# Layer-normed cross-attention, then a block-quantised gated feed-forward, in float32

A Trainium2 kernel in raw Bass, and a series of changes to it. Each change is traced through the code, then its result is given.

`attention` and then `feed_forward` each process T = 32 tiles of 128 rows, and the rows between them pass through the DRAM tensor `x1_dram`. Each part first prepares its weights in a block of its own: the tensor engine transposes them and, for all but `Wk` and `Wv`, the scalar engine writes a float32r high part and the vector engine writes the remainder as a low part. The main blocks run software pipelines: the tensor, scalar and vector engines unroll the first and last iterations in Python and run the middle ones in `Fori`. The gpsimd engine computes the reciprocal standard deviation, and the sync engine loads tiles into ring buffers (`xin` with 6 slots, `x1` with 4) and stores results. Within a block, order between engines comes from counting semaphores; `valid` drops tiles outside 0 to 31, and `reached` drops waits whose Python count is not positive.

## The inputs

The reference program's inputs, by name, type and shape:

~~~text
x: float32 [2, 2048, 512]
ctx_1024: float32 [2, 77, 512]
L0_xattn_Wq: float32 [512, 512]
L0_xattn_bq: float32 [512]
L0_xattn_Wk: float32 [512, 512]
L0_xattn_bk: float32 [512]
L0_xattn_Wv: float32 [512, 512]
L0_xattn_bv: float32 [512]
L0_xattn_Wo: float32 [512, 512]
L0_xattn_bo: float32 [512]
L0_ffn_w_gate: float32 [1408, 512]
L0_ffn_w_up: float32 [1408, 512]
L0_ffn_w_down: float32 [512, 1408]
~~~

## The kernel

This version passes the check below. Parts that the changes do not touch are left out, as marked.

~~~python
from contextlib import ExitStack
import concourse.bass as bass
from concourse import mybir
F32 = mybir.dt.float32
F32R = mybir.dt.float32r
BF16 = mybir.dt.bfloat16
I32 = mybir.dt.int32
ACT = mybir.ActivationFunctionType
ALU = mybir.AluOpType
AX = mybir.AxisListType
P = 128
B, SEQ, E = 2, 2048, 512
CTX = 77
HEADS, HD = 16, 32
FF = 1408
EC = E // P
FC = FF // P
T = B * SEQ // P
TB = SEQ // P
SCALE = float(HD) ** -0.5
LN_EPS = 1e-5
MASKED = -1.0e30
S_BANKS = 3
S_HEADS = 6
S_PARTS = [(0, 0, 4), (1, 4, 6), (1, 6, 8), (2, 8, 12), (3, 12, 16)]
HALF_HEADS = HEADS // 2
HALF_ROWS = HALF_HEADS * CTX
PV_CHUNKS = -(-HALF_ROWS // P)
VW = HD + 1
def pv_chunk(k):
    lo, hi = k * P, min((k + 1) * P, HALF_ROWS)
    return hi - lo, lo // CTX, (hi - 1) // CTX
PV_HEADS = max(pv_chunk(k)[2] - pv_chunk(k)[1] + 1 for k in range(PV_CHUNKS))
BLK = 16
QMAX = 6.0
TINY = 1e-12
TIES_DOWN = 1.0 - 2.0 ** -23
EXP_MASK = 0x7F800000
HALF_BIT = 0x00400000
ULP_SHIFT = 2.0 ** 22
ULP_FLOOR = 1.5 * ULP_SHIFT
GU_N = 352
GU = FF // GU_N
HQ_GROUPS = [(0, 4), (4, 8), (8, FC)]
def valid(t):
    return not isinstance(t, int) or 0 <= t < T
def reached(value):
    return not isinstance(value, int) or value > 0
def bcast(ap, n):
    return ap.unsqueeze(2).to_broadcast([ap.shape[0], ap.shape[1], n])
def blocks(ap):
    return ap.rearrange("p (b k) -> p b k", k=BLK)
class Quant:
    def __init__(self, ctx, nc, name, n):
        nb = n // BLK
        self.n, self.nb = n, nb
        sb = lambda s, shape: ctx.enter_context(nc.sbuf_tensor(f"{name}_{s}", shape, F32))
        sem = lambda s: ctx.enter_context(nc.semaphore(f"{name}_{s}"))
# ... lines 59 to 65 left out
    def normalise(self, v, src, done, n=None):
# ... lines 67 to 71 left out
        v.tensor_scalar(self.scale[:, 0:nb], self.amax[:, 0:nb], QMAX * TINY, 1.0 / QMAX,
                        ALU.max, ALU.mult).then_inc(self.scale_ready, 1)
        v.wait_ge(self.scale_ready, done)
        v.reciprocal(self.inv[:, 0:nb], self.scale[:, 0:nb]).then_inc(self.inv_ready, 1)
        v.wait_ge(self.inv_ready, done)
        v.tensor_scalar(self.ninv[:, 0:nb], self.inv[:, 0:nb], -TIES_DOWN, None,
                        ALU.mult).then_inc(self.ninv_ready, 1)
        v.wait_ge(self.ninv_ready, done)
        v.tensor_tensor(blocks(self.z[:, 0:n]), blocks(src), bcast(self.ninv[:, 0:nb], BLK),
                        ALU.mult).then_inc(self.z_ready, 1)
    def shift(self, s, done, n=None):
        n = n or self.n
        s.wait_ge(self.z_ready, done)
        s.activation(self.magic[:, 0:n], self.z[:, 0:n], ACT.Copy, scale=ULP_SHIFT).then_inc(self.shifted_ready, 1)
    def round(self, v, done, n=None):
# ... lines 87 to 92 left out
        v.scalar_tensor_tensor(out=z, in0=magic, scalar=ULP_FLOOR, in1=z,
                               op0=ALU.max, op1=ALU.add).then_inc(self.sum_ready, 1)
        v.wait_ge(self.sum_ready, done)
        v.scalar_tensor_tensor(out=z, in0=magic, scalar=ULP_FLOOR, in1=z,
                               op0=ALU.max, op1=ALU.subtract).then_inc(self.grid_ready, 1)
        v.wait_ge(self.grid_ready, done)
    def rescale(self, v, out, n=None):
        n = n or self.n
        return v.tensor_tensor(blocks(out), blocks(self.z[:, 0:n]), bcast(self.scale[:, 0:n // BLK], BLK), ALU.mult)
def split_matmuls(pe, out, pairs, rhs_slice=None):
    n = len(pairs)
# ... lines 104 to 109 left out
def attention(nc, x, ctx_in, Wq, bq, Wk, bk, Wv, bv, Wo, bo, x1_dram):
    with ExitStack() as ctx:
        sb = lambda name, shape, dt=F32: ctx.enter_context(nc.sbuf_tensor(name, shape, dt))
        sem = lambda name: ctx.enter_context(nc.semaphore(name))
# ... lines 114 to 117 left out
        half_neg = sb("half_neg", [P, 1])
        eps = sb("eps", [P, 1])
        wqh, wql = sb("wqh", [P, EC, E], F32R), sb("wql", [P, EC, E], F32R)
        woh, wol = sb("woh", [P, EC, E], F32R), sb("wol", [P, EC, E], F32R)
# ... lines 122 to 126 left out
        with ExitStack() as sctx:
            ssb = lambda name, shape, dt=F32: sctx.enter_context(nc.sbuf_tensor(name, shape, dt))
            sps = lambda name, shape, dt=F32: sctx.enter_context(nc.psum_tensor(name, shape, dt))
            ssem = lambda name: sctx.enter_context(nc.semaphore(name))
# ... lines 131 to 150 left out
            def _(sp):
                sp.dma_start(cin[:], ctx_in.rearrange("b s d -> s b d")).then_inc(in_loaded, 16)
                for i, row in enumerate((bv, bo)):
                    sp.dma_start(brow[:, i, :], row.rearrange("(a n) -> a n", a=1)).then_inc(in_loaded, 16)
                for i, row in enumerate((bq, bk)):
                    sp.dma_start(bias_nat[:, i, :], row.rearrange("(c p) -> c p", p=P)).then_inc(in_loaded, 16)
                for i, w in enumerate((Wk, Wv, Wq, Wo)):
                    sp.dma_start(w_nat[i][:], w.rearrange("(c p) d -> p c d", p=P)).then_inc(w_loaded[i], 16)
                sp.wait_ge(v_ready, B)
                sp.wait_ge(zeroed, 2)
                placed = 0
                for b in range(B):
                    for half in range(2):
                        for k in range(PV_CHUNKS):
                            rows, h0, h1 = pv_chunk(k)
                            for h in range(h0, h1 + 1):
                                lo = max(h * CTX, k * P)
                                hi = min((h + 1) * CTX, k * P + rows)
                                sp.dma_start(
                                    vbd[lo - k * P:hi - k * P, b, half * PV_CHUNKS + k, (h - h0) * VW:(h - h0 + 1) * VW],
                                    vext[lo - h * CTX:hi - h * CTX, b, half * HALF_HEADS + h, :],
                                ).then_inc(v_placed, 16)
                                placed += 1
                sp.wait_ge(v_placed, 16 * placed)
            @block.gpsimd
            def _(pool):
                pool.memset(ident[:], 0.0).then_inc(ident_zero, 1)
                pool.memset(mask[:], 0.0).then_inc(ident_zero, 1)
                pool.wait_ge(ident_zero, 2)
                pool.affine_select(out=ident[:], in_=ident[:], compare_op=ALU.not_equal, fill=1.0, base=0,
                                   pattern=[[-1, P]], channel_multiplier=1).then_inc(ident_ready, 1)
                pool.affine_select(out=mask[:, 0, :], in_=mask[:, 0, :], compare_op=ALU.is_ge, fill=MASKED, base=0,
                                   pattern=[[-1, CTX]], channel_multiplier=1).then_inc(const_ready, 1)
                pool.memset(ones[:], 1.0).then_inc(const_ready, 1)
                pool.memset(half_neg[:], -0.5).then_inc(const_ready, 1)
                pool.memset(eps[:], LN_EPS)
                pool.memset(vext[:, :, :, HD:VW], 1.0).then_inc(const_ready, 1)
                pool.memset(kbd[:], 0.0).then_inc(zeroed, 1)
                pool.memset(vbd[:], 0.0).then_inc(zeroed, 1)
            @block.tensor
            def _(pe):
                pe.wait_ge(ident_ready, 1)
                pe.wait_ge(in_loaded, 16 * 5)
                for b in range(B):
                    for c in range(EC):
                        pe.transpose(kp[:, b, c * P:c * P + CTX], cin[:, b, c * P:(c + 1) * P], ident[0:CTX, 0:CTX])
                for i in range(2):
                    last = pe.transpose(vp[:, 0, 8 * i:8 * i + EC], bias_nat[:, i, :], ident[0:EC, 0:EC])
                last.then_inc(small_done, 1)
                pe.wait_ge(const_ready, 4)
                pe.matmul(vp[:, 1, :], ones[:], brow[:, 1, :], start=True, stop=True).then_inc(bo_done, 1)
                for i in range(4):
                    pe.wait_ge(w_loaded[i], 16)
                    for d in range(EC):
                        n = i * EC + d
                        if n >= 4:
                            pe.wait_ge(wth_ready, n - 3)
                            if n >= 12:
                                pe.wait_ge(wtl_ready, n - 11)
                        for c in range(EC):
                            last = pe.transpose(tp[:, d, c * P:(c + 1) * P], w_nat[i][:, c, d * P:(d + 1) * P], ident[:])
                        last.then_inc(wt_done, 1)
                    if i == 1:
                        pe.wait_ge(small_ready, 3)
                        pe.wait_ge(bo_ready, 1)
                        pe.wait_ge(wth_ready, 2 * EC)
                        for c in range(EC):
                            for d in range(EC):
                                last = pe.matmul(kp[:, c // 2, (c % 2) * 256:(c % 2) * 256 + B * CTX],
                                                 wkt[:, d, c * P:(c + 1) * P],
                                                 ctxT[:, d, :, :].rearrange("p b s -> p (b s)"),
                                                 start=(d == 0), stop=(d == EC - 1))
                        last.then_inc(k_done, 1)
                        for b in range(B):
                            for d in range(EC):
                                pe.matmul(vp[0:CTX, b, :], ctxT[:, d, b, :], wvt[:, d, :], start=(d == 0), stop=False)
                            pe.matmul(vp[0:CTX, b, :], ones[:, 0:CTX], brow[:, 0, :], start=False,
                                      stop=True).then_inc(v_done, 1)
            @block.scalar
            def _(act):
                for n in range(4 * EC):
                    act.wait_ge(wt_done, n + 1)
                    dst = (wkt, wvt, wqh, woh)[n // EC]
                    act.activation(dst[:, n % EC, :], tp[:, n % EC, :], ACT.Copy).then_inc(wth_ready, 1)
                    if n == 2 * EC - 1:
                        act.wait_ge(k_done, 1)
                        act.wait_ge(zeroed, 1)
                        act.wait_ge(small_ready, 3)
                        for b in range(B):
                            for c in range(EC):
                                for i in range(4):
                                    r = slice(i * HD, (i + 1) * HD)
                                    o = (c % 2) * 256 + b * CTX
                                    last = act.activation(kbd[r, b, c, i * CTX:(i + 1) * CTX],
                                                          kp[r, c // 2, o:o + CTX], ACT.Identity,
                                                          bias=bkc[r, c:c + 1], scale=1.0)
                        last.then_inc(k_ready, 1)
                        act.wait_ge(const_ready, 4)
                        for b in range(B):
                            act.wait_ge(v_done, b + 1)
                            act.activation(vext[:, b, :, 0:HD], vp[0:CTX, b, :].rearrange("s (h d) -> s h d", d=HD),
                                           ACT.Copy).then_inc(v_ready, 1)
            @block.vector
            def _(dve):
                dve.wait_ge(ident_ready, 1)
                dve.tensor_copy(ident16[:], ident[:])
                dve.wait_ge(small_done, 1)
                dve.tensor_copy(ctxT[:].rearrange("p c b s -> p b c s"),
                                kp[:].rearrange("p b (c s) -> p b c s", s=P)[:, :, :, 0:CTX]).then_inc(small_ready, 1)
                dve.tensor_copy(bqc[:], vp[:, 0, 0:EC]).then_inc(small_ready, 1)
                dve.tensor_copy(bkc[:], vp[:, 0, 8:8 + EC]).then_inc(small_ready, 1)
                dve.wait_ge(bo_done, 1)
                dve.tensor_copy(bo_all[:], vp[:, 1, :]).then_inc(bo_ready, 1)
                for n in range(2 * EC, 4 * EC):
                    dve.wait_ge(wth_ready, n + 1)
                    hi, lo = ((wqh, wql), (woh, wol))[n // EC - 2]
                    dve.tensor_tensor(lo[:, n % EC, :], tp[:, n % EC, :], hi[:, n % EC, :].bitcast(F32),
                                      ALU.subtract).then_inc(wtl_ready, 1)
        RING = 6
        xin = sb("xin", [P, RING, E])
        stats = sb("stats", [P, 6])
        mv = sb("mv", [P, 2])
        veps = sb("veps", [P, 1])
        rstd = sb("rstd", [P, 1])
        xn = sb("xn", [P, E])
        xnh, xnl = sb("xnh", [P, EC, P], F32R), sb("xnl", [P, EC, P], F32R)
        qt = sb("qt", [P, EC, P])
        smax = sb("smax", [P, HEADS])
        nsmax = sb("nsmax", [P, HEADS])
        probs = sb("probs", [P, HEADS * CTX])
        probsT = sb("probsT", [P, 2 * PV_CHUNKS, P])
        rsum = sb("rsum", [P, HEADS])
        att = sb("att", [P, E])
        ath, atl = sb("ath", [P, EC, P], F32R), sb("atl", [P, EC, P], F32R)
        x1 = sb("x1", [P, 2, E])
        ps = lambda name, shape: ctx.enter_context(nc.psum_tensor(name, shape, F32))
        xn_ps = ps("xn_ps", [P, 512])
        q_ps = ps("q_ps", [P, EC, P])
        s_ps = ps("s_ps", [P, S_BANKS, 512])
        o_ps = ps("o_ps", [P, 2, 512])
        w_ps = ps("w_ps", [P, 512])
        x_loaded = sem("x_loaded")
        stats_ready, mv_ready, veps_ready, rstd_ready, xn_ready = (sem(n) for n in (
            "stats_ready", "mv_ready", "veps_ready", "rstd_ready", "xn_ready"))
        xb_ready = sem("xb_ready")
        xnT_done, xnh_ready, xnl_ready = sem("xnT_done"), sem("xnh_ready"), sem("xnl_ready")
        q_done, q_ready = sem("q_done"), sem("q_ready")
        s_done, smax_ready, nsmax_ready, probs_ready = (sem(n) for n in ("s_done", "smax_ready", "nsmax_ready", "probs_ready"))
        pT_done, pT_ready = sem("pT_done"), sem("pT_ready")
        pv_done, rsum_ready, att_ready = sem("pv_done"), sem("rsum_ready"), sem("att_ready")
        atT_done, ath_ready, atl_ready = sem("atT_done"), sem("ath_ready"), sem("atl_ready")
        wo_done, x1_ready, x1_stored = sem("wo_done"), sem("x1_ready"), sem("x1_stored")
        x_t = x.rearrange("b (t p) d -> (b t) p d", p=P)
        x1_t = x1_dram.rearrange("(t p) d -> t p d", p=P)
        FIRST, LAST = -2, T + 1
        LOOP_FROM, LOOP_TO = 3, T - 2
        block = ctx.enter_context(nc.Block())
        @block.sync
        def _(sp):
            def load(t):
                if reached(t):
                    sp.wait_ge(x_loaded, 16 * t)
                sp.dma_start(xin[:, t % RING, :], x_t[t]).then_inc(x_loaded, 16)
            def store(t):
                sp.wait_ge(x1_ready, t + 1)
                if reached(t):
                    sp.wait_ge(x1_stored, 16 * t)
                sp.dma_start(x1_t[t], x1[:, t % 2, :]).then_inc(x1_stored, 16)
            for t in range(RING):
                load(t)
            for t in range(T - RING):
                store(t)
                load(t + RING)
            for t in range(T - RING, T):
                store(t)
            sp.wait_ge(x1_stored, 16 * T)
        @block.gpsimd
        def _(pool):
            def tile(t):
                pool.wait_ge(mv_ready, t + 1)
                if reached(t):
                    pool.wait_ge(rstd_ready, t)
                pool.tensor_tensor(veps[:], mv[:, 1:2], eps[:], ALU.add).then_inc(veps_ready, 1)
                pool.wait_ge(veps_ready, t + 1)
                pool.tensor_tensor(rstd[:], veps[:], half_neg[:], ALU.pow).then_inc(rstd_ready, 1)
                pool.wait_ge(xn_ready, t + 1)
                pool.tensor_tensor(xin[:, t % RING, :], xin[:, t % RING, :], bo_all[:], ALU.add).then_inc(xb_ready, 1)
            with pool.Fori(0, T) as t:
                tile(t)
        @block.tensor
        def _(pe):
            def project_q(a, chunks):
                if chunks[0] == 0:
                    pe.wait_ge(xnh_ready, a + 1)
                    pe.wait_ge(xnl_ready, a + 1)
                    if reached(a):
                        pe.wait_ge(q_ready, a)
                for m in chunks:
                    cols = slice(m * P, (m + 1) * P)
                    last = split_matmuls(pe, q_ps[:, m, :], [
                        (wqh[:, d, cols], wql[:, d, cols], xnh[:, d, :], xnl[:, d, :]) for d in range(EC)])
                if chunks[-1] == EC - 1:
                    last.then_inc(q_done, 1)
            def transpose_att(t):
                pe.wait_ge(att_ready, 2 * (t + 1))
                if reached(t):
                    pe.wait_ge(x1_ready, t)
                for c in range(EC):
                    last = pe.transpose(w_ps[:, c * P:(c + 1) * P], att[:, c * P:(c + 1) * P], ident[:])
                last.then_inc(atT_done, 1)
            def transpose_probs(t):
                pe.wait_ge(probs_ready, S_BANKS * (t + 1))
                for i in range(2 * PV_CHUNKS):
                    half, k = divmod(i, PV_CHUNKS)
                    rows = pv_chunk(k)[0]
                    at = half * HALF_ROWS + k * P
                    last = pe.transpose(s_ps[0:rows, i // 4, (i % 4) * P:(i % 4 + 1) * P], probs[:, at:at + rows], ident[:])
                    if i % 4 == 3 or i == 2 * PV_CHUNKS - 1:
                        last.then_inc(pT_done, 1)
            def transpose_xn(t):
                pe.wait_ge(xn_ready, t + 1)
                if reached(t):
                    pe.wait_ge(xnl_ready, t)
                for c in range(EC):
                    last = pe.transpose(xn_ps[:, c * P:(c + 1) * P], xn[:, c * P:(c + 1) * P], ident[:])
                last.then_inc(xnT_done, 1)
            def project_out(t):
                pe.wait_ge(ath_ready, t + 1)
                pe.wait_ge(atl_ready, t + 1)
# ... lines 380 to 409 left out
            def iteration(a):
# ... lines 411 to 424 left out
                if valid(a - 1):
                    probs_v(a - 1)
            for a in range(FIRST, LOOP_FROM):
                iteration(a)
            with pe.Fori(LOOP_FROM, LOOP_TO) as a:
                iteration(a)
            for a in range(LOOP_TO, LAST + 1):
                iteration(a)
        @block.scalar
        def _(act):
# ... lines 435 to 463 left out
            def iteration(a):
# ... lines 465 to 470 left out
                if valid(a):
                    exps(a)
            for a in range(FIRST, LOOP_FROM):
                iteration(a)
            with act.Fori(LOOP_FROM, LOOP_TO) as a:
                iteration(a)
            for a in range(LOOP_TO, LAST + 1):
                iteration(a)
        @block.vector
        def _(dve):
# ... lines 481 to 486 left out
            def q_bias(t):
                dve.wait_ge(q_done, t + 1)
                if reached(t):
                    dve.wait_ge(s_done, S_BANKS * t)
                dve.tensor_tensor(qt[:], q_ps[:], bcast(bqc[:], P), ALU.add).then_inc(q_ready, 1)
            def xn_low(t):
                dve.wait_ge(xnh_ready, t + 1)
                dve.tensor_tensor(xnl[:].rearrange("p c k -> p (c k)"), xn_ps[:],
                                  xnh[:].rearrange("p c k -> p (c k)").bitcast(F32), ALU.subtract).then_inc(xnl_ready, 1)
            def residual(t):
                dve.wait_ge(wo_done, t + 1)
                dve.wait_ge(xb_ready, t + 1)
                if reached(t - 1):
                    dve.wait_ge(x1_stored, 16 * (t - 1))
                dve.tensor_tensor(x1[:, t % 2, :], w_ps[:], xin[:, t % RING, :], ALU.add).then_inc(x1_ready, 1)
            def score_max(t):
                if reached(t):
                    dve.wait_ge(probs_ready, S_BANKS * t)
                for bank in range(S_BANKS):
# ... lines 506 to 510 left out
                    dve.wait_ge(smax_ready, S_BANKS * t + bank + 1)
                    dve.tensor_scalar(nsmax[:, h0:h1], smax[:, h0:h1], -SCALE, None, ALU.mult).then_inc(nsmax_ready, 1)
            def normalise_att(t):
                if reached(t):
                    dve.wait_ge(atT_done, t)
                for half in range(2):
# ... lines 517 to 521 left out
                    dve.tensor_tensor(att[:, half * 256:(half + 1) * 256].rearrange("p (h d) -> p h d", d=HD),
                                      o[:, :, 0:HD], bcast(rsum[:, heads], HD), ALU.mult).then_inc(att_ready, 1)
            def layer_norm(t):
                xt = xin[:, t % RING, :]
                dve.wait_ge(x_loaded, 16 * (t + 1))
                dve.bn_stats(stats[:], xt).then_inc(stats_ready, 1)
                dve.wait_ge(stats_ready, 1)
                dve.wait_ge(stats_ready, t + 1)
                dve.bn_aggr(mv[:], stats[:]).then_inc(mv_ready, 1)
                dve.wait_ge(rstd_ready, t + 1)
                if reached(t):
                    dve.wait_ge(xnT_done, t)
                dve.tensor_scalar(xn[:], xt, mv[:, 0:1], rstd[:, 0:1], ALU.subtract, ALU.mult).then_inc(xn_ready, 1)
            def iteration(a):
                if valid(a - 2):
# ... lines 537 to 547 left out
                if valid(a + 2):
                    layer_norm(a + 2)
            for a in range(FIRST, LOOP_FROM):
                iteration(a)
            with dve.Fori(LOOP_FROM, LOOP_TO) as a:
                iteration(a)
            for a in range(LOOP_TO, LAST + 1):
                iteration(a)
def feed_forward(nc, x1_dram, w_gate, w_up, w_down, out):
    with ExitStack() as ctx:
        sb = lambda name, shape, dt=F32: ctx.enter_context(nc.sbuf_tensor(name, shape, dt))
        sem = lambda name: ctx.enter_context(nc.semaphore(name))
        ident = sb("f_ident", [P, P])
        half_neg = sb("f_half_neg", [P, 1])
        eps = sb("f_eps", [P, 1])
        wgh, wgl = sb("wgh", [P, EC, FF], F32R), sb("wgl", [P, EC, FF], F32R)
        wuh, wul = sb("wuh", [P, EC, FF], F32R), sb("wul", [P, EC, FF], F32R)
        wdh, wdl = sb("wdh", [P, FC, E], F32R), sb("wdl", [P, FC, E], F32R)
        with ExitStack() as sctx:
            ssb = lambda name, shape, dt=F32: sctx.enter_context(nc.sbuf_tensor(name, shape, dt))
            ssem = lambda name: sctx.enter_context(nc.semaphore(name))
# ... lines 569 to 571 left out
            w_ps = [sctx.enter_context(nc.psum_tensor(f"wt_ps{i}", [P, 4, P], F32)) for i in range(2)]
# ... lines 573 to 580 left out
            wd_t = w_down.rearrange("(r p) f -> r p f", p=P)
            down_pieces = [(r, c0, c1) for c0, c1 in HQ_GROUPS for r in range(EC)]
            DOWN = [down_pieces[i:i + 2] for i in range(0, len(down_pieces), 2)]
            STEPS = FC + len(DOWN)
            block = sctx.enter_context(nc.Block())
            @block.sync
            def _(sp):
                def load(step, sources):
                    if reached(step - 3):
                        for i in range(2):
                            sp.wait_ge(quant[i].z_ready, step - 3)
                    if reached(step):
                        sp.wait_ge(w_loaded, 32 * step)
                    for i, src in enumerate(sources):
                        sp.dma_start(w_in[:, i, step % 4, 0:src.shape[1]], src).then_inc(w_loaded, 16)
                for f in range(FC):
                    load(f, (wg_t[f], wu_t[f]))
                for n, pieces in enumerate(DOWN):
                    load(FC + n, [wd_t[r][:, c0 * P:c1 * P] for r, c0, c1 in pieces])
            @block.gpsimd
            def _(pool):
                pool.memset(half_neg[:], -0.5)
                pool.memset(eps[:], LN_EPS)
                pool.memset(ident[:], 0.0).then_inc(ident_zero, 1)
                pool.wait_ge(ident_zero, 1)
                pool.affine_select(out=ident[:], in_=ident[:], compare_op=ALU.not_equal, fill=1.0, base=0,
                                   pattern=[[-1, P]], channel_multiplier=1).then_inc(ident_ready, 1)
            @block.vector
            def _(dve):
                def quantise(step, n):
                    dve.wait_ge(w_loaded, 32 * (step + 1))
                    for i in range(2):
                        quant[i].normalise(dve, w_in[:, i, step % 4, 0:n], step + 1, n)
                    for i in range(2):
                        quant[i].round(dve, step + 1, n)
                        if reached(step):
                            dve.wait_ge(wT_done[i], step)
                        quant[i].rescale(dve, w_q[:, i, 0:n], n).then_inc(w_q_ready[i], 1)
                def low(step, i, dst, src, n):
                    dve.wait_ge(wh_ready[i], step + 1)
                    dve.tensor_tensor(dst, w_ps[i][:, 0:n, :], src.bitcast(F32), ALU.subtract).then_inc(wl_ready[i], 1)
                with dve.Fori(0, FC) as f:
                    quantise(f, E)
                    low(f, 0, wgl[:, :, bass.ds(f * P, P)], wgh[:, :, bass.ds(f * P, P)], EC)
                    low(f, 1, wul[:, :, bass.ds(f * P, P)], wuh[:, :, bass.ds(f * P, P)], EC)
                for n, pieces in enumerate(DOWN):
                    quantise(FC + n, (pieces[0][2] - pieces[0][1]) * P)
                    for i, (r, c0, c1) in enumerate(pieces):
                        low(FC + n, i, wdl[:, c0:c1, r * P:(r + 1) * P], wdh[:, c0:c1, r * P:(r + 1) * P], c1 - c0)
            @block.tensor
            def _(pe):
                pe.wait_ge(ident_ready, 1)
                def transpose(step, n):
                    for i in range(2):
                        pe.wait_ge(w_q_ready[i], step + 1)
                        if reached(step):
                            pe.wait_ge(wl_ready[i], step)
                        for c in range(n):
                            last = pe.transpose(w_ps[i][:, c, :], w_q[:, i, c * P:(c + 1) * P], ident[:])
                        last.then_inc(wT_done[i], 1)
                with pe.Fori(0, FC) as f:
                    transpose(f, EC)
                for n, pieces in enumerate(DOWN):
                    transpose(FC + n, pieces[0][2] - pieces[0][1])
            @block.scalar
            def _(act):
                def shift(step, n):
                    for i in range(2):
                        quant[i].shift(act, step + 1, n)
                def high(step, i, dst, n):
                    act.wait_ge(wT_done[i], step + 1)
                    act.activation(dst, w_ps[i][:, 0:n, :], ACT.Copy).then_inc(wh_ready[i], 1)
                with act.Fori(0, FC) as f:
                    shift(f, E)
                    high(f, 0, wgh[:, :, bass.ds(f * P, P)], EC)
                    high(f, 1, wuh[:, :, bass.ds(f * P, P)], EC)
                for n, pieces in enumerate(DOWN):
                    shift(FC + n, (pieces[0][2] - pieces[0][1]) * P)
                    for i, (r, c0, c1) in enumerate(pieces):
                        high(FC + n, i, wdh[:, c0:c1, r * P:(r + 1) * P], c1 - c0)
        RING = 4
        x1 = sb("f_x1", [P, RING, E])
        stats = sb("f_stats", [P, 6])
        mv = sb("f_mv", [P, 2])
        veps = sb("f_veps", [P, 1])
        rstd = sb("f_rstd", [P, 1])
        xn = sb("f_xn", [P, E])
        xq = sb("xq", [P, E])
        xqh, xql = sb("xqh", [P, EC, P], F32R), sb("xql", [P, EC, P], F32R)
        silu = sb("silu", [P, 2, GU_N])
        hid = sb("hid", [P, FF])
        hidq = sb("hidq", [P, FF])
        hqh, hql = sb("hqh", [P, FC, P], F32R), sb("hql", [P, FC, P], F32R)
        y = sb("y", [P, 2, E])
        xquant = Quant(ctx, nc, "xquant", E)
        hquant = Quant(ctx, nc, "hquant", FF)
        ps = lambda name, shape: ctx.enter_context(nc.psum_tensor(name, shape, F32))
        xq_ps = ps("xq_ps", [P, EC, P])
        g_ps = ps("g_ps", [P, 2, 512])
        u_ps = ps("u_ps", [P, 2, 512])
        hq_ps = ps("hq_ps", [P, 2, 4, P])
        d_ps = ps("d_ps", [P, E])
        x1_loaded = sem("f_x1_loaded")
        stats_ready, mv_ready, veps_ready, rstd_ready, xn_ready = (sem(n) for n in (
            "f_stats_ready", "f_mv_ready", "f_veps_ready", "f_rstd_ready", "f_xn_ready"))
        xq_ready, xqT_done, xqh_ready, xql_ready = (sem(n) for n in ("xq_ready", "xqT_done", "xqh_ready", "xql_ready"))
        gate_done, up_done, silu_ready, hid_ready = (sem(n) for n in ("gate_done", "up_done", "silu_ready", "hid_ready"))
        hq_ready, hqT_done, hqh_ready, hql_ready = (sem(n) for n in ("hq_ready", "hqT_done", "hqh_ready", "hql_ready"))
        down_done, y_ready, y_stored = sem("down_done"), sem("y_ready"), sem("y_stored")
        x1_t = x1_dram.rearrange("(t p) d -> t p d", p=P)
        out_t = out.rearrange("b (t p) d -> (b t) p d", p=P)
        NG = len(HQ_GROUPS)
        FIRST, LAST = -1, T
        LOOP_FROM, LOOP_TO = 3, T - 1
        block = ctx.enter_context(nc.Block())
        @block.sync
        def _(sp):
            def load(t):
                if reached(t):
                    sp.wait_ge(x1_loaded, 16 * t)
                sp.dma_start(x1[:, t % RING, :], x1_t[t]).then_inc(x1_loaded, 16)
            def store(t):
                sp.wait_ge(y_ready, t + 1)
                if reached(t):
                    sp.wait_ge(y_stored, 16 * t)
                sp.dma_start(out_t[t], y[:, t % 2, :]).then_inc(y_stored, 16)
            for t in range(RING):
                load(t)
            for t in range(T - RING):
                store(t)
                load(t + RING)
            for t in range(T - RING, T):
                store(t)
            sp.wait_ge(y_stored, 16 * T)
        @block.gpsimd
        def _(pool):
            with pool.Fori(0, T) as t:
                pool.wait_ge(mv_ready, t + 1)
                pool.tensor_tensor(veps[:], mv[:, 1:2], eps[:], ALU.add).then_inc(veps_ready, 1)
                pool.wait_ge(veps_ready, t + 1)
                pool.tensor_tensor(rstd[:], veps[:], half_neg[:], ALU.pow).then_inc(rstd_ready, 1)
        @block.tensor
        def _(pe):
            def transpose_xq(t):
                pe.wait_ge(xq_ready, t + 1)
                if reached(t):
                    pe.wait_ge(xql_ready, t)
                for c in range(EC):
                    last = pe.transpose(xq_ps[:, c, :], xq[:, c * P:(c + 1) * P], ident[:])
                last.then_inc(xqT_done, 1)
            def gate_up(t, c):
                if c == 0:
                    pe.wait_ge(xqh_ready, t + 1)
                    pe.wait_ge(xql_ready, t + 1)
                cols = slice(c * GU_N, (c + 1) * GU_N)
                if reached(GU * t + c - 1):
                    pe.wait_ge(silu_ready, GU * t + c - 1)
                split_matmuls(pe, g_ps[:, c % 2, 0:GU_N], [
                    (xqh[:, d, :], xql[:, d, :], wgh[:, d, cols], wgl[:, d, cols]) for d in range(EC)
                ]).then_inc(gate_done, 1)
                if reached(GU * t + c - 1):
                    pe.wait_ge(hid_ready, GU * t + c - 1)
                split_matmuls(pe, u_ps[:, c % 2, 0:GU_N], [
                    (xqh[:, d, :], xql[:, d, :], wuh[:, d, cols], wul[:, d, cols]) for d in range(EC)
                ]).then_inc(up_done, 1)
            def transpose_hq(t, g):
                pe.wait_ge(hq_ready, t + 1)
                if reached(NG * t + g - 1):
                    pe.wait_ge(hql_ready, NG * t + g - 1)
                c0, c1 = HQ_GROUPS[g]
                for c in range(c0, c1):
                    last = pe.transpose(hq_ps[:, g % 2, c - c0, :], hidq[:, c * P:(c + 1) * P], ident[:])
                last.then_inc(hqT_done, 1)
            def down(t):
                if reached(t):
                    pe.wait_ge(y_ready, t)
                for g, (c0, c1) in enumerate(HQ_GROUPS):
                    pe.wait_ge(hqh_ready, NG * t + g + 1)
                    pe.wait_ge(hql_ready, NG * t + g + 1)
                    for c in range(c0, c1):
                        pe.matmul(d_ps[:], hqh[:, c, :], wdh[:, c, :], start=(c == 0), stop=False)
                        pe.matmul(d_ps[:], hqh[:, c, :], wdl[:, c, :], start=False, stop=False)
                        last = pe.matmul(d_ps[:], hql[:, c, :], wdh[:, c, :], start=False, stop=(c == FC - 1))
                last.then_inc(down_done, 1)
            def iteration(a):
# ... lines 766 to 778 left out
                if valid(a - 1):
                    transpose_hq(a - 1, 2)
                    down(a - 1)
            for a in range(FIRST, LOOP_FROM):
                iteration(a)
            with pe.Fori(LOOP_FROM, LOOP_TO) as a:
                iteration(a)
            for a in range(LOOP_TO, LAST + 1):
                iteration(a)
        @block.scalar
        def _(act):
            def silu_of_gate(t, c):
                act.wait_ge(gate_done, GU * t + c + 1)
                if reached(GU * t + c - 1):
                    act.wait_ge(hid_ready, GU * t + c - 1)
                act.activation(silu[:, c % 2, :], g_ps[:, c % 2, 0:GU_N], ACT.Silu).then_inc(silu_ready, 1)
            def hq_high(t, g):
                act.wait_ge(hqT_done, NG * t + g + 1)
                if g == 0 and reached(t):
                    act.wait_ge(down_done, t)
                c0, c1 = HQ_GROUPS[g]
                act.activation(hqh[:, c0:c1, :], hq_ps[:, g % 2, 0:c1 - c0, :], ACT.Copy).then_inc(hqh_ready, 1)
            def xq_high(t):
                act.wait_ge(xqT_done, t + 1)
                if reached(t):
                    act.wait_ge(up_done, GU * t)
                act.activation(xqh[:], xq_ps[:], ACT.Copy).then_inc(xqh_ready, 1)
            def iteration(a):
                if valid(a):
                    silu_of_gate(a, 0)
                if valid(a + 1):
                    xquant.shift(act, a + 2)
                if valid(a):
                    silu_of_gate(a, 1)
                if valid(a - 1):
                    hq_high(a - 1, 0)
                if valid(a):
                    silu_of_gate(a, 2)
                if valid(a - 1):
                    hq_high(a - 1, 1)
                if valid(a):
                    silu_of_gate(a, 3)
                if valid(a + 1):
                    xq_high(a + 1)
                if valid(a - 1):
                    hq_high(a - 1, 2)
                if valid(a):
                    hquant.shift(act, a + 1)
            for a in range(FIRST, LOOP_FROM):
                iteration(a)
            with act.Fori(LOOP_FROM, LOOP_TO) as a:
                iteration(a)
            for a in range(LOOP_TO, LAST + 1):
                iteration(a)
        @block.vector
        def _(dve):
            def gate_times_up(t, c):
                dve.wait_ge(silu_ready, GU * t + c + 1)
                dve.wait_ge(up_done, GU * t + c + 1)
                dve.tensor_tensor(hid[:, c * GU_N:(c + 1) * GU_N], u_ps[:, c % 2, 0:GU_N], silu[:, c % 2, :],
                                  ALU.mult).then_inc(hid_ready, 1)
            def norm_stats(t):
                dve.wait_ge(x1_loaded, 16 * (t + 1))
                dve.bn_stats(stats[:], x1[:, t % RING, :]).then_inc(stats_ready, 1)
                dve.wait_ge(stats_ready, 1)
                dve.wait_ge(stats_ready, t + 1)
                dve.bn_aggr(mv[:], stats[:]).then_inc(mv_ready, 1)
            def norm_apply(t):
                dve.wait_ge(rstd_ready, t + 1)
                dve.tensor_scalar(xn[:], x1[:, t % RING, :], mv[:, 0:1], rstd[:, 0:1],
                                  ALU.subtract, ALU.mult).then_inc(xn_ready, 1)
                dve.wait_ge(xn_ready, t + 1)
            def xq_round(t):
                xquant.round(dve, t + 1)
                if reached(t):
                    dve.wait_ge(xqT_done, t)
                xquant.rescale(dve, xq[:]).then_inc(xq_ready, 1)
            def xq_low(t):
                dve.wait_ge(xqh_ready, t + 1)
                dve.tensor_tensor(xql[:], xq_ps[:], xqh[:].bitcast(F32), ALU.subtract).then_inc(xql_ready, 1)
            def hq_round(t):
                hquant.round(dve, t + 1)
                if reached(t):
                    dve.wait_ge(hqT_done, NG * t)
                hquant.rescale(dve, hidq[:]).then_inc(hq_ready, 1)
            def hq_low(t, g):
                dve.wait_ge(hqh_ready, NG * t + g + 1)
                c0, c1 = HQ_GROUPS[g]
                dve.tensor_tensor(hql[:, c0:c1, :], hq_ps[:, g % 2, 0:c1 - c0, :], hqh[:, c0:c1, :].bitcast(F32),
                                  ALU.subtract).then_inc(hql_ready, 1)
            def add_residual(t):
                dve.wait_ge(down_done, t + 1)
                if reached(t - 1):
                    dve.wait_ge(y_stored, 16 * (t - 1))
                dve.tensor_tensor(y[:, t % 2, :], d_ps[:], x1[:, t % RING, :], ALU.add).then_inc(y_ready, 1)
            def iteration(a):
                if valid(a - 2):
                    add_residual(a - 2)
                if valid(a + 1):
                    norm_stats(a + 1)
                if valid(a):
                    gate_times_up(a, 0)
                if valid(a + 1):
                    norm_apply(a + 1)
                    xquant.normalise(dve, xn[:], a + 2)
                if valid(a):
                    gate_times_up(a, 1)
# ... lines 886 to 899 left out
                if valid(a):
                    dve.wait_ge(hid_ready, GU * (a + 1))
                    hquant.normalise(dve, hid[:], a + 1)
                    hq_round(a)
            for a in range(FIRST, LOOP_FROM):
                iteration(a)
            with dve.Fori(LOOP_FROM, LOOP_TO) as a:
                iteration(a)
            for a in range(LOOP_TO, LAST + 2):
                iteration(a)
def program(nc, x, ctx_in, Wq, bq, Wk, bk, Wv, bv, Wo, bo, w_gate, w_up, w_down, out):
    x1_dram = nc.dram_tensor("x1_dram", (B * SEQ, E), F32, kind="Internal").ap()
    attention(nc, x, ctx_in, Wq, bq, Wk, bk, Wv, bv, Wo, bo, x1_dram)
    feed_forward(nc, x1_dram, w_gate, w_up, w_down, out)
_INS = ['x', 'ctx_1024', 'L0_xattn_Wq', 'L0_xattn_bq', 'L0_xattn_Wk', 'L0_xattn_bk', 'L0_xattn_Wv', 'L0_xattn_bv',
        'L0_xattn_Wo', 'L0_xattn_bo', 'L0_ffn_w_gate', 'L0_ffn_w_up', 'L0_ffn_w_down']
def kernel(**inputs):
    import numpy as _np
    import concourse.bacc as _bacc
    from concourse.bass_utils import run_bass_kernel_spmd as _run
    nc = _bacc.Bacc("TRN2", target_bir_lowering=False, num_devices=1)
    arrays, args = {}, []
    for name in _INS:
        a = _np.ascontiguousarray(inputs[name])
        arrays[f"in_{name}_dram"] = a
        args.append(nc.dram_tensor(f"in_{name}_dram", a.shape, mybir.dt.from_np(a.dtype), kind="ExternalInput").ap())
    args.append(nc.dram_tensor("out_0_dram", (B, SEQ, E), F32, kind="ExternalOutput").ap())
# ... lines 927 to 930 left out
~~~

## The check

Each version is built for the chip and then run in the instruction-level simulator with its race detector on. The run must end, and the outputs must be finite and agree with the reference within bounds. A version can fail by a data race (a PSUM bank conflict among them), a semaphore race, a deadlock, NaN or inf, wrong values, a read of memory that it has not written, or a refusal by the build. The simulator fills memory that was never written with NaN and refuses most reads of bytes that still belong to an earlier tile.

## Change 1, to the kernel above

~~~diff
--- before.py
+++ after.py
@@ -716,7 +716,7 @@
         def _(pool):
             with pool.Fori(0, T) as t:
                 pool.wait_ge(mv_ready, t + 1)
-                pool.tensor_tensor(veps[:], mv[:, 1:2], eps[:], ALU.add).then_inc(veps_ready, 1)
+                pool.tensor_scalar(veps[:], mv[:, 1:2], LN_EPS, 1.0, ALU.add, ALU.mult).then_inc(veps_ready, 1)
                 pool.wait_ge(veps_ready, t + 1)
                 pool.tensor_tensor(rstd[:], veps[:], half_neg[:], ALU.pow).then_inc(rstd_ready, 1)
         @block.tensor
@@ -840,7 +840,6 @@
             def norm_stats(t):
                 dve.wait_ge(x1_loaded, 16 * (t + 1))
                 dve.bn_stats(stats[:], x1[:, t % RING, :]).then_inc(stats_ready, 1)
-                dve.wait_ge(stats_ready, 1)
                 dve.wait_ge(stats_ready, t + 1)
                 dve.bn_aggr(mv[:], stats[:]).then_inc(mv_ready, 1)
             def norm_apply(t):
~~~

In `feed_forward`, the gpsimd engine now forms `veps` with a `tensor_scalar` on the constant `LN_EPS` instead of a `tensor_tensor` with `eps`, and `norm_stats` drops its `stats_ready` wait for 1. Two things are to be checked: whether `veps` still receives variance plus `LN_EPS` before the `pow` reads it, and whether `bn_aggr` reads `stats` only after that tile's `bn_stats` has completed.

`pool.tensor_scalar(veps[:], mv[:, 1:2], LN_EPS, 1.0, ALU.add, ALU.mult)` computes (variance + 1e-5) times 1.0. It adds 1 to `veps_ready` per tile, and `pool.wait_ge(veps_ready, t + 1)` still stands before the `pow`. The Trainium skill's GPSIMD Engine Reference says that consecutive Pool instructions are no barrier between the cores, and that a wait on the producer's semaphore supplies the order; that wait is kept. The next tile's write of `veps` needs `mv_ready` at t + 2. The `bn_aggr` that supplies it is issued after `norm_apply(t)`, which waits for `rstd_ready` at t + 1. So `veps` holds the same sum and outlives its reader.

`bn_stats` adds 1 to `stats_ready` per tile, and `norm_stats` runs for tiles 0 to 31. The Trainium skill's page "VectorE: DVE Perf Modes" says that the DRAIN after each op does not make a same-engine read after write safe, and that a semaphore removes the stale read. `dve.wait_ge(stats_ready, t + 1)` is that semaphore wait. Since t + 1 is at least 1, it contains the deleted wait for 1, and `bn_aggr` reads finished statistics.

Verdict: it passes the check.

Result: the version passed the check.

## Change 2, to the kernel above

~~~diff
--- before.py
+++ after.py
@@ -691,7 +691,7 @@
         out_t = out.rearrange("b (t p) d -> (b t) p d", p=P)
         NG = len(HQ_GROUPS)
         FIRST, LAST = -1, T
-        LOOP_FROM, LOOP_TO = 3, T - 1
+        LOOP_FROM, LOOP_TO = 4, T - 1
         block = ctx.enter_context(nc.Block())
         @block.sync
         def _(sp):
~~~

The change raises `LOOP_FROM` in `feed_forward` from 3 to 4, so iteration 3 is unrolled in Python on the tensor, scalar and vector engines. Two things are to be checked: whether the unrolled `iteration(3)` waits for and adds the same semaphore counts as its loop form, and whether the `x1` and `y` slots chosen by `t % RING` and `t % 2` stay right when `Fori` starts at 4.

`valid` returns true for tiles 1 to 4, which `iteration(3)` reaches with offsets from a - 2 to a + 1, and also for any loop variable. The same branches therefore run. The counts at a = 3 agree: `silu_of_gate(3, 0)` waits for `hid_ready` 11, `xq_high(4)` for `up_done` 16 and `down(2)` for `y_ready` 2. `add_residual(1)` calls `reached(0)`, which is false, and so drops a wait for `y_stored` at 0, which is always met. `range(-1, 4)`, then 4 to 30, then 31 onwards cover each iteration once.

Slots come from the tile index, not the trip number. Iteration 3 uses `x1` slot 1 in `add_residual(1)`; iteration 4 uses slot 1 again in `norm_stats(5)`. `load(5)` follows `store(1)`, which waits for `y_ready` 2, so the residual has read the slot. `norm_stats(5)` waits for `x1_loaded` 96, and each load waits for the one before it. `add_residual(2)` rewrites `y` slot 0 after `y_stored` reaches 16, when `store(0)` is complete.

Verdict: it passes the check.

Result: the version passed the check.

## Change 3, to the kernel above

~~~diff
--- before.py
+++ after.py
@@ -303,7 +303,7 @@
         x_t = x.rearrange("b (t p) d -> (b t) p d", p=P)
         x1_t = x1_dram.rearrange("(t p) d -> t p d", p=P)
         FIRST, LAST = -2, T + 1
-        LOOP_FROM, LOOP_TO = 3, T - 2
+        LOOP_FROM, LOOP_TO = 4, T - 2
         block = ctx.enter_context(nc.Block())
         @block.sync
         def _(sp):
~~~

The change raises `LOOP_FROM` in `attention` from 3 to 4, so iteration 3 is unrolled in Python on the tensor, scalar and vector engines. Two things are to be checked: whether every tile index used inside the loop from 4 to `LOOP_TO` lies in 0 to `T - 1`, and whether `xin[:, t % RING, :]` names the slot that the sync engine loaded for that tile on both sides of the boundary.

With T = 32, `LOOP_TO` is 30, so `Fori` runs a from 4 to 29. The bounds `FIRST, LAST = -2, T + 1` match furthest offsets of -2 and +2, printed as `valid(a - 2)` and `valid(a + 2)`. Inside the loop these give tiles 2 to 31, and `valid`, which accepts every loop variable, admits nothing outside 0 to 31. In the unrolled `iteration(3)`, `residual(1)` drops a wait for `x1_stored` at 0, which any count meets.

The sync engine loads tile t into `xin[:, t % RING, :]` with `RING` 6, in Python loops that do not use `LOOP_FROM`. `layer_norm(5)` in iteration 3 reads slot 5, and `layer_norm(6)` in iteration 4 reads slot 0. Tile 6 is loaded after `store(0)`, which waits for `x1_ready` 1, so `residual(0)` has finished with slot 0. `layer_norm(6)` waits for `x_loaded` 112; each load waits for 16 per earlier load, so 112 means that tiles 0 to 6 have landed. Both sides of the boundary name the loaded slot.

Verdict: it passes the check.

Result: the version passed the check.

## Change 4, on top of change 3

~~~diff
--- before.py
+++ after.py
@@ -335,7 +335,8 @@
                 pool.tensor_tensor(rstd[:], veps[:], half_neg[:], ALU.pow).then_inc(rstd_ready, 1)
                 pool.wait_ge(xn_ready, t + 1)
                 pool.tensor_tensor(xin[:, t % RING, :], xin[:, t % RING, :], bo_all[:], ALU.add).then_inc(xb_ready, 1)
-            with pool.Fori(0, T) as t:
+            tile(0)
+            with pool.Fori(1, T) as t:
                 tile(t)
         @block.tensor
         def _(pe):
@@ -619,10 +620,13 @@
                 def low(step, i, dst, src, n):
                     dve.wait_ge(wh_ready[i], step + 1)
                     dve.tensor_tensor(dst, w_ps[i][:, 0:n, :], src.bitcast(F32), ALU.subtract).then_inc(wl_ready[i], 1)
-                with dve.Fori(0, FC) as f:
+                def gate_up_step(f):
                     quantise(f, E)
                     low(f, 0, wgl[:, :, bass.ds(f * P, P)], wgh[:, :, bass.ds(f * P, P)], EC)
                     low(f, 1, wul[:, :, bass.ds(f * P, P)], wuh[:, :, bass.ds(f * P, P)], EC)
+                gate_up_step(0)
+                with dve.Fori(1, FC) as f:
+                    gate_up_step(f)
                 for n, pieces in enumerate(DOWN):
                     quantise(FC + n, (pieces[0][2] - pieces[0][1]) * P)
                     for i, (r, c0, c1) in enumerate(pieces):
@@ -638,7 +642,8 @@
                         for c in range(n):
                             last = pe.transpose(w_ps[i][:, c, :], w_q[:, i, c * P:(c + 1) * P], ident[:])
                         last.then_inc(wT_done[i], 1)
-                with pe.Fori(0, FC) as f:
+                transpose(0, EC)
+                with pe.Fori(1, FC) as f:
                     transpose(f, EC)
                 for n, pieces in enumerate(DOWN):
                     transpose(FC + n, pieces[0][2] - pieces[0][1])
@@ -691,7 +696,7 @@
         out_t = out.rearrange("b (t p) d -> (b t) p d", p=P)
         NG = len(HQ_GROUPS)
         FIRST, LAST = -1, T
-        LOOP_FROM, LOOP_TO = 3, T - 1
+        LOOP_FROM, LOOP_TO = 4, T - 1
         block = ctx.enter_context(nc.Block())
         @block.sync
         def _(sp):
~~~

The change peels step 0 off the gpsimd `tile` loop and off the vector and tensor loops over `FC`, and raises `LOOP_FROM` in `feed_forward` to 4. Two things are to be checked: whether `gate_up_step` and `transpose` each run once for every step from 0 to `FC - 1`, and whether the waits that `reached` omits at step 0 are ones that nothing depends on.

`gate_up_step(0)` and `dve.Fori(1, FC)` run steps 0 and 1 to 10, which is 11 calls; the `DOWN` loop adds steps 11 to 16. `transpose(0, EC)` and `pe.Fori(1, FC)` give the tensor engine the same 17 steps, and the scalar engine keeps `Fori(0, FC)` plus six. `z_ready`, `w_q_ready[i]`, `wT_done[i]` and `wl_ready[i]` therefore each gain 1 per step, and every wait for `step + 1` has its increment.

At step 0, `quantise` omits `dve.wait_ge(wT_done[i], step)`, `transpose` omits `pe.wait_ge(wl_ready[i], step)`, and `tile(0)` omits `pool.wait_ge(rstd_ready, t)`. Each asks for 0. They protect `w_q`, `w_ps[i]` and `veps` from being overwritten while the preceding step uses them, and step 0 has no preceding step. Step 1 waits for 1 on each of these semaphores, which step 0 supplied. In `feed_forward`, the unrolled `iteration(3)` omits a wait for `y_stored` at 0 in `add_residual(1)`; `y` slot 1 has held no earlier tile. Nothing depends on an omitted wait.

Verdict: it passes the check.

Result: the version passed the check.

## Change 5, on top of change 4

~~~diff
--- before.py
+++ after.py
@@ -335,8 +335,7 @@
                 pool.tensor_tensor(rstd[:], veps[:], half_neg[:], ALU.pow).then_inc(rstd_ready, 1)
                 pool.wait_ge(xn_ready, t + 1)
                 pool.tensor_tensor(xin[:, t % RING, :], xin[:, t % RING, :], bo_all[:], ALU.add).then_inc(xb_ready, 1)
-            tile(0)
-            with pool.Fori(1, T) as t:
+            with pool.Fori(0, T) as t:
                 tile(t)
         @block.tensor
         def _(pe):
~~~

The change folds the peeled `tile(0)` in `attention` back into the gpsimd loop, which again runs as `Fori(0, T)`, while the other engines' loops keep their bounds. Two things are to be checked: whether the wait for `rstd_ready` at `t`, emitted for a loop variable, can be met on the first pass, and whether `xb_ready` counts each tile once, after the `xin` slot that `residual` reads is updated.

`reached` returns true for a loop variable, so the pass with t = 0 carries `pool.wait_ge(rstd_ready, t)` with the value 0, and a count of 0 meets it. That pass also waits for `mv_ready` at 1, which `layer_norm(0)` supplies in the vector engine's unrolled `iteration(-2)`. The `pow` then raises `rstd_ready` to 1, which `layer_norm(0)` awaits before writing `xn`. On a later pass t, the t earlier passes have issued t `pow` instructions, so the wait for t is met and `veps` is free.

`Fori(0, T)` makes 32 passes, and each adds 1 to `xb_ready`, as `tile(0)` plus 31 passes did in the version it starts from. The add into `xin[:, t % RING, :]` stands behind `pool.wait_ge(xn_ready, t + 1)`, so `layer_norm(t)` has finished reading the slot. `residual(t)` waits for `xb_ready` at t + 1, which reaches 32 for tile 31. The slot is reloaded with tile t + 6 after `store(t)`, which waits for `x1_ready` at t + 1, hence after that residual.

Verdict: it passes the check.

Result: the version passed the check.
